# A change to a kernel

A Trainium2 kernel in raw Bass. Each change is traced through the code before it is run; then its result is given, and at the end why.

## The inputs

From the reference program:

~~~python
kernel_name = 'mk_metaformer_d1_conv_nchw256_r4_6d8907'
~~~

The reference program's inputs, by name, type and shape:

~~~text
x: float32 [32, 64, 56, 56]
L0_conv_move1_bias: float32 [64]
L0_conv_w3: float32 [64, 64, 3, 3]
L0_conv_bn1_gamma: float32 [64]
L0_conv_bn1_beta: float32 [64]
L0_conv_bn1_mean: float32 [64]
L0_conv_bn1_var: float32 [64]
L0_conv_prelu1_move: float32 [64]
L0_conv_prelu1_slope: float32 [64]
L0_conv_prelu1_bias: float32 [64]
L0_conv_move2_bias: float32 [64]
L0_conv_w_pw: float32 [64, 64, 1, 1]
L0_conv_bn2_gamma: float32 [64]
L0_conv_bn2_beta: float32 [64]
L0_conv_bn2_mean: float32 [64]
L0_conv_bn2_var: float32 [64]
L0_conv_prelu2_move: float32 [64]
L0_conv_prelu2_slope: float32 [64]
L0_conv_prelu2_bias: float32 [64]
L0_ffn_gate_w: float32 [64, 8]
L0_ffn_gate_b: float32 [8]
L0_ffn_w1: float32 [8, 64, 256]
L0_ffn_b1: float32 [8, 256]
L0_ffn_w2: float32 [8, 256, 64]
L0_ffn_b2: float32 [8, 64]
~~~

## The kernel

This version passes the check below. Parts that the changes do not touch are left out, as marked.

~~~python
import concourse.bass as bass
from concourse import mybir
from contextlib import ExitStack
def metaformer_kernel(nc, x, move1, w3, g1, be1, mu1, va1, pm1, ps1, pb1, move2, w_pw,
                      g2, be2, mu2, va2, pm2, ps2, pb2, gate_w, gate_b, w1, b1, w2, b2, out):
    fp32, bf16 = mybir.dt.float32, mybir.dt.bfloat16
    i32, u32 = mybir.dt.int32, mybir.dt.uint32
    ALU, ACT, AX = mybir.AluOpType, mybir.ActivationFunctionType, mybir.AxisListType
    ds = bass.ds
    IMAGES, C, H, W = x.shape
    E, _, F = w1.shape
    HW = H * W
    PAIRS = IMAGES // 2
    P = 2 * C
# ... lines 15 to 17 left out
    NCH = H // CHUNK_ROWS
    CW = CHUNK_ROWS * W
    TILES = -(-HW // P)
    LAST = HW - (TILES - 1) * P
    SLOTS = 2 * TILES
    assert 2 * LAST == P
    GROUP = 4
    RGROUP = 3
    NG = -(-TILES // RGROUP)
    ME = 2 * E
    GW = P + 2 * E
    HP, WP = H + 2, W + 2
    TAPS = 9
    XBUF, ZBUF = 4, 3
    GATE, TOKEN, KIND = C, C + 1, C + 2
    UNIT = C + 3
    PLACE = 4
    WIDE = 3 * C
    SUPER = 256
    SUB = SUPER // P
    TP = TOKENS // 2
    GROUPS = E * (E + 1) // 2
# ... lines 40 to 44 left out
    PACK = 1 << (HW + SUPER).bit_length()
    MID = 128
    assert NSUP - MID <= 256 and PACK * NSUP < 1 << 24
    HC = F // C
# ... lines 49 to 52 left out
    STRIDE = 12
    LOAD_AT, STORE_AFTER, ADD_AT, LAG = 63, 19, 62, 13
# ... lines 55 to 60 left out
    PIECES = (13, 12)
    assert sum(PIECES) == TILES and PIECES[0] * GROUPS + GROUPS <= 512
    FILL_ROW, OPEN_ROW = 32, 64
    KROWS = OPEN_ROW + 1
    piece_at = [sum(PIECES[:q]) for q in range(len(PIECES))]
    NPIECE = len(PIECES)
# ... lines 67 to 83 left out
    PJ = 28
    PP = HW // PJ
# ... lines 86 to 88 left out
    with ctx:
        def sb(name, shape, dt=fp32):
            return ctx.enter_context(nc.sbuf_tensor(name, shape, dt))
        def sem(name):
            return ctx.enter_context(nc.semaphore(name))
# ... lines 94 to 103 left out
        X = sb("X", [P, XBUF * HW])
# ... lines 105 to 120 left out
        var2, r0, ra, rb, rst = (sb(n, [P, SLOTS]) for n in ("var2", "r0", "ra", "rb", "rst"))
        mx, imin, ssum, prob, posn = (
            sb(n, [P, SLOTS]) for n in ("mx", "imin", "ssum", "prob", "posn"))
        rowid, newid, part, own, smaller, larger, swapped, group = (
            sb(n, [P, TILES]) for n in ("rowid", "newid", "part", "own", "smaller", "larger", "swapped", "group"))
        rowi, parti, owni = (sb(n, [P, TILES], i32) for n in ("rowi", "parti", "owni"))
        onegroup = sb("onegroup", [P, TILES, GROUPS], bf16)
        rowsel2 = sb("rowsel2", [P, PIECES[0], GROUPS])
        onenew = sb("onenew", [P, TILES, GROUPS], bf16)
        tile_tot2 = sb("tile_tot2", [KROWS, GROUPS], bf16)
        fill, opened, grown, upto, jump, every = (
            sb(n, [P, GROUPS]) for n in ("fill", "opened", "grown", "upto", "jump", "every"))
        addi = sb("addi", [P, GROUPS], i32)
        newb = sb("newb", [P, GROUPS], bf16)
        used = sb("used", [P, 1])
# ... lines 136 to 139 left out
        rowsel = sb("rowsel", [P, SLOTS, E])
        onehot = sb("onehot", [P, SLOTS, E], bf16)
        tile_tot = sb("tile_tot", [SLOTS, E], bf16)
        idx = sb("idx", [P, 2, TILES], u32)
        base = sb("base", [P, E])
        tokf = sb("tokf", [P, TILES])
# ... lines 146 to 151 left out
        ones = sb("ones", [P, P], bf16)
        earlier = sb("earlier", [SLOTS, SLOTS], bf16)
# ... lines 154 to 156 left out
        at_tile = sb("at_tile", [P, 2 * TILES - 1], bf16)
        gw2 = sb("gw2", [P, E])
        gb = sb("gb", [P, E])
        WB = sb("WB", [P, TAPS + 1, P], bf16)
        W3 = part_of(X2, P, C * TAPS)
        ABSW = part_of(X2, P, C * TAPS)
        SW = part_of(X2, P, TAPS + 1, P)
# ... lines 164 to 167 left out
        NPAR = len(PARAMS)
        PROWS = NPAR + E * HC + E
# ... lines 170 to 174 left out
        RTH = RT.rearrange("p r j (h w) -> p r j h w", h=2)
        XT = part_of(X, P, 2, SUPER)
        HB = part_of(X, P, 2, HC, SUPER)
        WR = part_of(X, P, RING, WCOLS)
        YS = part_of(X, P, 2, SUPER)
# ... lines 180 to 187 left out
        RX = ROWS[:].rearrange("p a k r -> p (a k r)")
        kinds = part_of(N2S, 1, NSUP)
        bank = [ctx.enter_context(nc.psum_tensor(f"bank{n}", [P, 512], fp32)) for n in range(8)]
        CEN, VARP, CONV, PW, SPREAD, PRE = bank[0], bank[1], bank[2:4], bank[4], bank[5], bank[7]
        second = [g > 0 and group_slot[g] == group_slot[g - 1] for g in range(NG)]
        ROWP = [PRE if second[g] else bank[6] for g in range(NG)]
        TOT0, SUM0 = SLOTS * E, SLOTS * E + E
        TOT2, SUM2 = SUM0 + E, PIECES[0] * GROUPS
# ... lines 196 to 236 left out
        s_rs = sem("row_std")
        s_sh = sem("logits_shifted")
        s_ex = sem("exponentials")
        s_oh = sem("onehot_ready")
# ... lines 241 to 247 stand in the diff
        s_t2 = sem("group_tile_totals")
        s_t2c = sem("group_totals_copied")
        s_pq = sem("group_prefix_ready")
        s_pv = sem("group_prefix_read")
        s_x2s = [sem(f"block_stored_{j}") for j in range(NCH)]
        s_rr = sem("rows_routed")
        s_sl = sem("rows_scaled")
# ... lines 255 to 277 left out
        s_past = sem("waits_passed")
        s_out = [sem("out_even_stored"), sem("out_odd_stored")]
        block = ctx.enter_context(nc.Block())
# ... lines 281 to 287 stand in the diff
            if isinstance(count, int) and count <= 0:
                return
            eng.wait_ge(s, count)
# ... lines 291 to 302 left out
        class Pair:
            def __init__(self, n, odd):
                self.n, self.odd = n, odd
            def x(self, c=0, width=HW):
                return ds((self.n % XBUF) * HW + c, width)
            def z(self, c=0, width=CW):
                return ds((self.n % ZBUF) * HW + c, width)
        def software_pipeline(eng, stage, constants=None):
            def run(i, odd):
# ... lines 312 to 318 stand in the diff
            for i in range(-1, 4):
                run(i, i % 2)
            with eng.Fori(0, PAIRS // 2 - 3) as n:
                run(n * 2 + 4, 0)
                run(n * 2 + 5, 1)
            for i in range(PAIRS - 2, PAIRS + 1):
                run(i, i % 2)
        def hidden(q):
            return (bank[2][:, 0:SUPER], bank[3][:, 0:SUPER], bank[2][:, SUPER:2 * SUPER], bank[4][:, 0:SUPER])[q]
        def image_bank(odd, g):
            return bank[1] if (odd + g) % 2 == 0 else bank[6]
        def units(p):
            return ROWS[:, p.odd].rearrange("p k (u w) -> p k u w", w=UNIT)
# ... lines 332 to 342 left out
        def _(pool):
# ... lines 344 to 349 left out
            for t, v in ((ident, 0.0), (pick_var, 0.0), (pick_bc, 0.0), (upper, 1.0), (ones, 1.0),
                         (earlier, 1.0), (PAD, 0.0), (row_weights, 0.0), (at_tile, 0.0), (earlier2, 0.0)):
# ... lines 352 to 356 left out
            step(pool.affine_select(out=ident[:], in_=ident[:], compare_op=ALU.not_equal, fill=1.0,
                                    base=0, pattern=[[-1, P]], channel_multiplier=1))
            step(pool.affine_select(out=center[:], in_=center[:], compare_op=ALU.not_equal, fill=1.0 - 1.0 / C,
                                    base=0, pattern=[[-1, P]], channel_multiplier=1))
            step(pool.affine_select(out=upper[:], in_=upper[:], compare_op=ALU.is_ge, fill=0.0,
                                    base=0, pattern=[[1, P]], channel_multiplier=-1))
            step(pool.affine_select(out=earlier[:], in_=earlier[:], compare_op=ALU.is_gt, fill=0.0,
                                    base=0, pattern=[[1, SLOTS]], channel_multiplier=-1))
            for h in range(2):
                part = pick_var[h * C:h * C + C]
# ... lines 367 to 383 left out
            step(pool.affine_select(out=earlier2[0:TILES, :], in_=earlier2[0:TILES, :], compare_op=ALU.is_gt, fill=0.0,
                                    base=0, pattern=[[1, TILES]], channel_multiplier=-1))
            step(pool.iota(SPARES[:].rearrange("p r j -> p (r j)"), pattern=[[PLACE * P, RING * SUB]], base=0,
                           channel_multiplier=PLACE, allow_small_or_imprecise_dtypes=True))
# ... lines 388 to 390 left out
            for h in range(2):
                b = slice(h * C, h * C + C)
                first, last = biases[b, :, :, h], par[b, NPAR + E * HC:PROWS]
                for e in range(E):
                    g, m, k = slice(group_at[e], group_at[e + 1]), E - e, 3 * (h * E + e)
                    pool.tensor_copy(BB[b, g, 0:KT], first[:, e:e + 1, :].to_broadcast([C, m, KT])).then_inc(s_bb, 1)
# ... lines 397 to 399 left out
                    pool.tensor_copy(BB[b, g, 2 * KT], last[:, e:E] if h else last[:, e:e + 1].to_broadcast([C, m])).then_inc(s_bb, 1)
                    pool.wait_ge(s_bb, k + 3)
            def add_block(p, j):
                wait_apart(pool, s_q2, p.n * NCH + j + 1)
                wait_apart(pool, s_x2s[j], p.n * 16)
                old = next(g for g in range(NG) if last_chunk[g] >= j and (g + 1) * RGROUP * P >= (j + 1) * CW
                           or g == NG - 1)
                wait(pool, s_tr, (p.n - 1) * NG + old + 1)
                pool.tensor_tensor(X2[:, j * CW:(j + 1) * CW], Z[:, p.z(j * CW)], X[:, p.x(j * CW, CW)],
                                   ALU.add).then_inc(s_x2, 1)
            def scatter_tiles(p, first, end):
                for k in range(first, end):
                    m = P if k < TILES - 1 else LAST
                    pool.indirect_dma_start(
                        rows, bass.IndirectOffsetOnAxis(ap=idx[0:m, p.odd, k:k + 1], axis=0),
                        ROWS[0:m, p.odd, k, :], None).then_inc(s_sc[p.odd][k // RGROUP], 16)
            def one_pass(con, rou, sca):
                for c in range(NCH):
# ... lines 418 to 429 stand in the diff
            for i in range(4):
                run(i, i % 2)
            with pool.Fori(0, PAIRS // 2 - 2) as n_i:
                run(n_i * 2 + 4, 0)
                run(n_i * 2 + 5, 1)
            for i in range(PAIRS, PAIRS + 2):
# ... lines 436 to 445 left out
        def _(sp):
            def load(p):
                sp.dma_start(X[:, p.x()], x_v[ds(p.n, 1)].rearrange("a p m -> (a p) m")).then_inc(s_x[p.odd], 16)
            load(Pair(0, 0))
# ... lines 450 to 457 left out
            sp.dma_start(gb[:, :], gate_b.rearrange("(a e) -> a e", a=1).to_broadcast([P, E])).then_inc(s_gate, 16)
            def load_block(q, odd):
                if isinstance(q, int) and q == 0:
                    for j in range(NCH):
                        sp.wait_ge(s_x2s[j], 16 * PAIRS)
                sp.dma_start(RX[:, odd * HW:odd * HW + HW], x2d[ds(q, 1)].rearrange("a p m -> (a p) m")).then_inc(s_rx[odd], 16)
# ... lines 464 to 477 left out
            def group_weights(e):
                g, m = slice(group_at[e], group_at[e + 1]), E - e
                sp.dma_start(wtab[g, 0:C, 0:F], w1[e:e + 1].to_broadcast([m, C, F])).then_inc(s_wtab, 16)
                sp.dma_start(wtab[g, C:P, 0:F], w1[e:E]).then_inc(s_wtab, 16)
                for t in range(KT):
                    rest = w2[e:E, t * P:(t + 1) * P, :]
                    for h, part in ((0, rest[0:1].to_broadcast([m, P, C])), (1, rest)):
                        at = W2_AT + (h * KT + t) * C
                        sp.dma_start(wtab[g, :, at:at + C], part).then_inc(s_wtab, 16)
# ... lines 487 to 501 left out
            for k in range(2):
                for g in range(NG):
                    sp.wait_ge(s_sc[k][g], 16 * scatters[g] * (PAIRS // 2))
            first_rows = row_pairs[0:NSUP * SUPER, :].rearrange("(b r) c -> r c b", r=SUPER)
            sp.dma_start(kinds[:, :], first_rows[0, KIND:KIND + 1, :], allow_slow_non_contiguous=True).then_inc(s_kind, 16)
            def load_rows(k, u):
                sp.dma_start(RT[:, u], row_pairs[ds(k * SUPER, SUPER), :].rearrange("(p j) c -> p j c", j=SUB)).then_inc(s_rt[u], 16)
# ... lines 509 to 515 left out
            def results_back(q, odd):
                last = LOAD_AT - LAG + odd * STRIDE
                for u in range(RING):
                    wait_apart(sp, s_back[u], (q - odd) * (SIDE * 16 * SUB // RING // 2) + ((last - u) // RING + 1) * (16 * SUB))
# ... lines 520 to 534 left out
            def store3(q, odd):
                wait(sp, s_c3, NG3 * (q + 1))
                sp.dma_start(out_v[ds(q, 1)].rearrange("a p m -> (a p) m"),
                             RX[:, odd * HW:odd * HW + HW]).then_inc(s_out[odd], 16)
# ... lines 539 to 564 left out
            for k in range(2):
                sp.wait_ge(s_out[k], 16 * PAIRS // 2)
        @block.tensor
        def _(pe):
            mm = nc.tensor.matmul
            pe.wait_ge(s_fill, FILLS)
            def parameters():
                pe.wait_ge(s_setstep, 1)
                nc.tensor.transpose(PRE[0:P, 0:PROWS], prow[:, :], ident[0:PROWS, 0:PROWS]).then_inc(s_setp, 1)
            def sign_weights():
                pe.wait_ge(s_gate, 48)
                mm(PW[:, GATE_AT:GATE_AT + E], center[:, :], gw2[:, :], start=True, stop=True)
                pe.wait_ge(s_sgn, 4)
                for t0 in range(0, TAPS + 1, GROUP):
                    bk = (CONV[0], CONV[1], PW)[t0 // GROUP]
                    for t in range(t0, min(t0 + GROUP, TAPS + 1)):
                        last = nc.tensor.transpose(bk[:, (t - t0) * P:(t - t0 + 1) * P], SW[:, t, :], ident[:, :])
                    last.then_inc(s_setp, 1)
            def bias_row():
                pe.wait_ge(s_gw, 1)
                mm(PRE[0:KROWS, 0:GW], col(CB).to_broadcast([P, KROWS]), row_weights[:, :],
                   start=True, stop=True).then_inc(s_setp, 1)
            def center_chunk(cen, c, alone):
                wait(pe, s_sq, cen.n * NCH + c - alone)
                mm(centered(c, alone)[:, 0:CW], center[:, :], X[:, cen.x(c * CW, CW)],
# ... lines 590 to 596 left out
            def group_piece(p, q):
                n, k0 = PIECES[q], piece_at[q]
                pe.wait_ge(s_t2c, p.n + 1)
                wait(pe, s_pv, p.n * NPIECE + q)
                if q == 0:
                    mm(PRE[:, SUM2:SUM2 + GROUPS], ones[0:TILES, :], tile_tot2[0:TILES, :], start=True, stop=True)
                mm(PRE[:, 0:n * GROUPS], upper[:, :], onegroup[:, k0:k0 + n, :].rearrange("p k g -> p (k g)"),
                   start=True, stop=False)
                for k in range(n):
                    last = mm(PRE[:, k * GROUPS:(k + 1) * GROUPS],
# ... lines 607 to 613 stand in the diff
                    norm, jn = (nor, c - 1) if c else (con, NCH - 1)
                    for_rows, rows_slot = (con, c) if c >= 2 else (rou, c + NCH)
                    if cen and c == 0:
                        wait(pe, s_x[cen.odd], (cen.n - cen.odd) * 8 + 16)
                        center_chunk(cen, 0, alone)
                    if con:
                        wait(pe, s_s1, con.n * NCH + min(c + 2, NCH))
                        wait(pe, s_z1, con.n * NCH + c - 1)
                        for t in range(TAPS):
                            dy, dx = t // 3, t % 3
                            last = mm(CONV[(con.odd + c) % 2][:, 0:CW], WB[:, t, :],
# ... lines 625 to 643 stand in the diff
                        wait(pe, s_xn, norm.n * NCH + jn)
                        mm(SPREAD[:, 0:CW], pick_bc[:, jn, :], RSTD1[:, :], start=True, stop=True).then_inc(s_bc, 1)
                    if late:
                        pe.wait_ge(s_s2, late.n * NCH + j + 1)
                        wait(pe, s_z2, late.n * NCH + j)
                        mm(PW[:, 0:CW], WB[:, TAPS, :], S2[:, (late.odd + j) % 2, :], start=True, stop=True).then_inc(s_pw, 1)
                    if for_rows:
                        for g in range(NG):
                            if group_slot[g] != rows_slot:
                                continue
# ... lines 654 to 660 stand in the diff
                                pe.wait_ge(s_br, 1)
                            m = len(group_tiles[g])
                            mm(ROWP[g][:, 0:m * GW], ones[0:KROWS, :], biasrow[:, 0:m, :].rearrange("p k w -> p (k w)"),
                               start=True, stop=False)
                            for k in group_tiles[g]:
                                at = k % RGROUP * GW
                                last = mm(ROWP[g][:, at:at + GW], X2[:, k * P:(k + 1) * P],
# ... lines 668 to 676 stand in the diff
                        by_expert = PRE[:, 0:SLOTS * E].rearrange("p (s e) -> p e s", e=E)
                        for e in range(E):
                            last = mm(by_expert[:, e, :], tile_tot[:, e:e + 1].to_broadcast([SLOTS, P]), earlier[:, :],
                                      start=False, stop=e == E - 1)
                        last.then_inc(s_pf, 1)
                    if cen:
                        if c < NCH - 1:
                            center_chunk(cen, c + 1, alone)
                        pe.wait_ge(s_sq, cen.n * NCH + c + 1)
                        if c == 0:
# ... lines 687 to 693 stand in the diff
            def super_pass(k, ring, t=True, l1=True, l2=True, back=True):
                if t:
                    u = (ring + 1) % RING
                    wait(pe, s_rt[u], (k + 1 - u) * (32 // RING) + 32)
                    wait_apart(pe, s_xt, k + 1)
                    for d in range(SUB):
                        for h in range(2):
                            last = mm(PT[h * C:h * C + C, d * P:(d + 1) * P], RTH[:, u, d, h, 0:C], ident[:, :],
                                      start=True, stop=True)
                    last.then_inc(s_pt, 1)
                if l1:
# ... lines 705 to 707 left out
                    for q in range(HC):
                        b = slice(q % 2 * C, q % 2 * C + C)
                        mm(hidden(q), WR[b, ring, q // 2 * P:(q // 2 + 1) * P], XT[b, ring % 2, :],
                           start=True, stop=True).then_inc(s_h, 1)
                if l2:
# ... lines 713 to 716 left out
                    for q in range(HC):
                        h = q % 2
                        at = W2_AT + (h * KT + q // 2) * C
                        last = mm(YT[h * C:h * C + C, 0:SUPER], WR[:, b, at:at + C], HB[:, b % 2, q, :],
                                  start=q < 2, stop=q >= HC - 2)
                    last.then_inc(s_y, 1)
                if back:
# ... lines 724 to 726 left out
                    for d in range(SUB):
                        last = nc.tensor.transpose(YB[:, d * P:(d + 1) * P], YS[:, b, d * P:(d + 1) * P], ident[:, :])
                    last.then_inc(s_yb, 1)
# ... lines 730 to 732 left out
            def image_group(q, odd, g):
# ... lines 734 to 736 left out
                for j in range(GROUP):
                    t = (g * GROUP + j) * P
                    last = nc.tensor.transpose(image_bank(odd, g)[:, j * PP:(j + 1) * PP], T3(odd)[:, t:t + P], ident[0:PP, 0:PP])
                last.then_inc(s_t3, 1)
# ... lines 741 to 756 left out
            for q in range(2 * ROUNDS, PAIRS):
# ... lines 758 to 760 left out
        def _(act):
            A = nc.scalar.activation
# ... lines 763 to 767 left out
            A(ABSP[:, :], WPW[:, :], ACT.Abs).then_inc(s_absw, 1)
            act.wait_ge(s_zero, 1)
            for h in range(2):
# ... lines 771 to 777 stand in the diff
                    for_rows, rows_slot = (con, c) if c >= 2 else (rou, c + NCH)
                    if nor and c == 0:
                        act.wait_ge(s_v1, nor.n + 1)
                        A(RA1[:, :], VAR1[:, :], ACT.Abs_reciprocal_sqrt).then_inc(s_sd1, 1)
                    if cen:
                        act.wait_ge(s_cen, cen.n * NCH + c + 1)
                        wait_apart(act, s_x2, (cen.n - ZBUF) * NCH + c + 1)
                        src = centered(c, not (nor or con))[:, 0:CW]
                        A(Z[:, cen.z(c * CW)], src, ACT.Copy).then_inc(s_xc, 1)
                        wait(act, s_vp, cen.n * NCH + c - 1)
                        A(SQ[:, (cen.odd + c) % 2, :], src, ACT.Square).then_inc(s_sq, 1)
                        if not (nor or con) and c == 2:
                            act.wait_ge(s_setstep, VAR_STEP)
                            A(col(TS, 2), col(TA, 2), ACT.Abs_reciprocal_sqrt).then_inc(s_setsd, 1)
                    if nor and c == 0:
                        wait_apart(act, s_sd1, nor.n + 1)
                        A(RB1[:, :], RA1[:, :], ACT.Square).then_inc(s_nw, 1)
                    if con:
                        wait_apart(act, s_z1, con.n * NCH + c + 1)
                        A(N1[:, c % 2, :], Z[:, con.z(c * CW)], ACT.Relu, bias=col(NB1P), scale=-1.0).then_inc(s_n1, 1)
# ... lines 798 to 806 left out
                    if con:
                        wait_apart(act, s_q1, con.n * NCH + c + 1)
                        A(S2[:, (con.odd + c) % 2, :], Z[:, con.z(c * CW)], ACT.Sign, bias=col(SG2)).then_inc(s_s2, 1)
                    if rou and c == 2:
                        act.wait_ge(s_rv, rou.n + 1)
                        A(r0[:, :], var2[:, :], ACT.Abs_reciprocal_sqrt).then_inc(s_rs, 1)
# ... lines 813 to 820 stand in the diff
                        for g in range(NG):
                            if group_slot[g] != rows_slot:
                                continue
# ... lines 824 to 831 left out
                            A(units(for_rows)[:, g * RGROUP:g * RGROUP + n, 0:2, 0:C],
# ... lines 833 to 835 left out
            software_pipeline(act, one_pass, s_const)
            PT, YT = bank[0], bank[5]
            def super_pass(k, ring, t=True, h=True, y=True, wide=True):
                if t:
# ... lines 840 to 842 left out
                    A(XT[:, b, :], PT[:, 0:SUPER], ACT.Copy).then_inc(s_xt, 1)
                if h:
                    wait(act, s_y, k - 1)
                    for q in (1, 0, 2):
                        wait(act, s_h, HC * k + (2 if q == 1 else HC - 1))
                        at = B1_AT + q % 2 * KT + q // 2
                        last = A(HB[:, ring % 2, q, :], hidden(q), ACT.Relu, bias=WR[:, ring, at:at + 1])
                    last.then_inc(s_ha, 1)
# ... lines 851 to 870 left out
        def _(dve):
# ... lines 872 to 930 left out
            rest, low = part16(rowsel), part16(cand)
            dve.wait_ge(s_setp, 5)
            step(V.memset(biasrow[:], 0.0))
            step(V.tensor_copy(high, PRE[0:KROWS, 0:GW]))
            step(V.tensor_tensor(rest, PRE[0:KROWS, 0:GW], high, ALU.subtract))
            step(V.tensor_copy(middle, rest))
            step(V.tensor_tensor(low, rest, middle, ALU.subtract))
            for r, piece in ((0, high), (FILL_ROW, middle), (OPEN_ROW, low)):
                step(V.tensor_copy(biasrow[r:r + 1], piece[r:r + 1].unsqueeze(1).to_broadcast([1, RGROUP, GW])))
            dve.sem_inc(s_br, 1)
            over = lambda ap, m: ap.unsqueeze(1).to_broadcast([P, SLOTS, m])
            spread = lambda ap: ap.unsqueeze(2).to_broadcast([P, SLOTS, E])
            images = lambda ap: ap.rearrange("p (h k) -> p k h", h=2)
            def route(p, c):
                r = [ROUTE_AT[c]]
                def op(ins, s=None):
                    if s is not None:
                        ins.then_inc(s, 1)
                        return
                    r[0] += 1
                    ins.then_inc(s_route, 1)
                    wait(dve, s_route, p.n * NROUTE + r[0])
# ... lines 953 to 955 left out
                if c == 1:
# ... lines 957 to 959 left out
                    op(V.scalar_tensor_tensor(out=rst[:], in0=rb[:], scalar=1.5, in1=r0[:], op0=ALU.add, op1=ALU.mult))
                    V.tensor_tensor(logit[:], LOGS[:, p.odd], spread(rst[:]), ALU.mult).then_inc(s_lr, 1)
                    dve.wait_ge(s_lr, p.n + 1)
# ... lines 963 to 1063 stand in the diff
                    for_rows, rows_slot = (con, c) if c >= 2 else (rou, c + NCH)
                    first = nor and c == 0
                    if first:
                        wait(dve, s_vp, (nor.n + 1) * NCH)
                        V.tensor_scalar(VAR1[:, :], VARP[0:2 * NCH, 0:CW], EPS_C, None, ALU.add).then_inc(s_v1, 1)
                    if con:
                        dve.wait_ge(s_cv, con.n * NCH + c + 1)
                        z = Z[:, con.z(c * CW)]
                        V.scalar_tensor_tensor(out=z, in0=CONV[(con.odd + c) % 2][:, 0:CW], scalar=col(S_), in1=z,
                                               op0=ALU.mult, op1=ALU.add).then_inc(s_z1, 1)
                    if norm:
                        dve.wait_ge(s_bc, norm.n * NCH + jn + 1)
# ... lines 1076 to 1085 stand in the diff
                    if late:
                        dve.wait_ge(s_pw, late.n * NCH + j + 1)
                        z = Z[:, late.z(j * CW)]
                        V.scalar_tensor_tensor(out=z, in0=PW[:, 0:CW], scalar=col(S_ + 1), in1=z,
                                               op0=ALU.mult, op1=ALU.add).then_inc(s_z2, 1)
                    if con:
                        dve.wait_ge(s_n1, con.n * NCH + c + 1)
                        z = Z[:, con.z(c * CW)]
                        V.scalar_tensor_tensor(out=z, in0=N1[:, c % 2, :], scalar=col(OM1), in1=z,
                                               op0=ALU.mult, op1=ALU.add).then_inc(s_q1, 1)
                    if first:
                        wait(dve, s_nw, nor.n * 2 + 2)
# ... lines 1098 to 1105 stand in the diff
                        V.scalar_tensor_tensor(out=z, in0=N2[:, j % 2, :], scalar=col(OMS), in1=z,
                                               op0=ALU.mult, op1=ALU.add).then_inc(s_q2, 1)
                    if for_rows:
# ... lines 1109 to 1119 stand in the diff
                    wait(dve, s_h, HC * k + HC)
                    wait(dve, s_y, k - 1)
                    q = HC - 1
                    at = B1_AT + q % 2 * KT + q // 2
                    V.tensor_scalar(HB[:, ring % 2, q, :], hidden(q), WR[:, ring, at:at + 1],
                                    0.0, ALU.add, ALU.max).then_inc(s_hb, 1)
                if fin:
# ... lines 1127 to 1135 left out
                    gstep(V.tensor_tensor(Y2[:].rearrange("p j (h c) -> p j h c", h=2),
                                          YB[:, 0:SUB * P].rearrange("p (j h c) -> p j h c", j=SUB, h=2),
                                          RTH[:, u, :, :, GATE:GATE + 1].to_broadcast([P, SUB, 2, C]), ALU.mult))
                    V.tensor_tensor(PAIRNO[:, u, :], RT[:, u, :, TOKEN], SPARES[:, u, :], ALU.max)
                    V.tensor_scalar(FINITE[:], Y2[:], 0.0, 0.0, ALU.mult, ALU.is_equal)
                    gstep(V.tensor_scalar(SGN[:], Y2[:], 0.0, None, ALU.is_gt))
                    gstep(V.scalar_tensor_tensor(out=SGN[:], in0=Y2[:], scalar=0.0, in1=SGN[:], op0=ALU.is_lt, op1=ALU.subtract))
# ... lines 1143 to 1145 left out
            def add_group(q, odd, g):
# ... lines 1147 to 1149 left out
                part = RX[:, odd * HW:odd * HW + HW].rearrange("p (t j) -> p j t", j=PJ)[:, g * GROUP:(g + 1) * GROUP, :]
                V.scalar_tensor_tensor(out=part, in0=image_bank(odd, g)[:, 0:GROUP * PP].rearrange("p (j t) -> p j t", t=PP),
                                       scalar=col(CB), in1=part, op0=ALU.add, op1=ALU.add).then_inc(s_c3, 1)
# ... lines 1153 to 1188 left out
~~~

## The check

Each version is built for the chip and then run in the instruction-level simulator with its race detector on. The run must end, and the outputs must be finite and agree with the reference within bounds. A version can fail by a data race, a semaphore race, a deadlock, NaN or inf, wrong values, a read of memory that it has not written, or a refusal by the build. The simulator fills memory that was never written with NaN and refuses most reads of bytes that still belong to an earlier tile.

## Change 1, to the kernel above

~~~diff
--- before.py
+++ after.py
@@ -241,7 +241,6 @@
         s_tt = sem("tile_totals")
         s_of = sem("tile_offsets")
         s_pf = sem("prefix_ready")
-        s_pb = sem("prefix_read")
         s_og = sem("group_onehot_ready")
         s_ng = sem("new_blocks_ready")
         s_nb = sem("new_blocks_selected")
@@ -281,7 +280,8 @@
         FILLS = 26
         GATE_AT = 3 * P
         VAR_STEP = 3
-        ROUTE_AT = (0, 0, 5, 14, 14, 17, 17, 23, 31)
+        ROUTE_AT = (0, 0, 5, 7, 8, 11, 12, 14, 14, 14, 15, 17, 17, 18, 24, 24, 27, 31)
+        SLICES = 5
         NROUTE = ROUTE_AT[-1]
         GSTEPS = 4
         def wait(eng, s, count):
@@ -312,7 +312,7 @@
                 pick = lambda k: Pair(i + k, (odd + k) % 2)
                 static = isinstance(i, int)
                 ok = lambda k: not static or 0 <= i + k < PAIRS
-                stage(*(pick(k) if ok(k) else None for k in (2, 1, 0, -1)))
+                stage(*(pick(k) if ok(k) else None for k in (2, 1, 0, -1, -2)))
             run(-2, 0)
             if constants:
                 eng.wait_ge(constants, 1)
@@ -418,12 +418,12 @@
                     late, j = (con, c - 1) if c else (rou, NCH - 1)
                     if late:
                         add_block(late, j)
-                    if sca:
-                        if c == 0:
+                    if sca and c:
+                        if c == 1:
                             wait_apart(pool, s_rr, sca.n + 1)
                             wait_apart(pool, s_rw, sca.n + 1)
                             wait_apart(pool, s_pad, sca.n * 16 + 16)
-                        scatter_tiles(sca, c * TILES // NCH, (c + 1) * TILES // NCH)
+                        scatter_tiles(sca, (c - 1) * TILES // (NCH - 1), c * TILES // (NCH - 1))
             def run(i, odd):
                 pick = lambda k: Pair(i + k, (odd + k) % 2) if not isinstance(i, int) or 0 <= i + k < PAIRS else None
                 one_pass(pick(0), pick(-1), pick(-2))
@@ -607,7 +607,7 @@
                               earlier2[:, k0 + k:k0 + k + 1].to_broadcast([KROWS, P]), tile_tot2[:, :],
                               start=False, stop=k == n - 1)
                 last.then_inc(s_pq, 1)
-            def one_pass(cen, nor, con, rou):
+            def one_pass(cen, nor, con, rou, old):
                 alone = not (nor or con)
                 for c in range(NCH):
                     late, j = (con, c - 1) if c else (rou, NCH - 1)
@@ -625,19 +625,8 @@
                                       S1[:, con.odd, c * CHUNK_ROWS + dy:(c + 1) * CHUNK_ROWS + dy, dx:dx + W],
                                       start=t == 0, stop=t == TAPS - 1)
                         last.then_inc(s_cv, 1)
-                    if rou and c == 4:
-                        pe.wait_ge(s_oh, rou.n + 1)
-                        for e in range(E):
-                            last = mm(PRE[0:SLOTS, TOT0 + e:TOT0 + e + 1], onehot[:, :, e], ones[:, 0:1],
-                                      start=True, stop=True)
-                        last.then_inc(s_tt, 1)
-                    if rou and c == 5:
-                        pe.wait_ge(s_og, rou.n + 1)
-                        pe.wait_ge(s_pb, rou.n + 1)
-                        for k in range(TILES):
-                            last = mm(PRE[0:TILES, TOT2:TOT2 + GROUPS], at_tile[:, TILES - 1 - k:2 * TILES - 1 - k],
-                                      onegroup[:, k, :], start=k == 0, stop=k == TILES - 1)
-                        last.then_inc(s_t2, 1)
+                    if rou and c == 6:
+                        group_piece(rou, 0)
                     if norm:
                         if c == 1:
                             pe.wait_ge(s_r1, norm.n + 1)
@@ -654,7 +643,7 @@
                             wait(pe, s_x2, for_rows.n * NCH + last_chunk[g] + 1)
                             before = [b for b in range(g) if second[b] == second[g]]
                             if second[g] and not before:
-                                wait(pe, s_rr, for_rows.n)
+                                wait(pe, s_pv, for_rows.n * NPIECE)
                             else:
                                 wait(pe, s_st, for_rows.n * NG + (before[-1] + 1 if before else 0))
                             if g == 0 and isinstance(for_rows.n, int) and for_rows.n == 0:
@@ -668,9 +657,12 @@
                                           row_weights[:, :], start=False, stop=k == group_tiles[g][-1])
                             last.then_inc(s_tr, 1)
                     if rou and c == 5:
-                        group_piece(rou, 0)
-                    if rou and c == 4:
+                        pe.wait_ge(s_og, rou.n + 1)
                         pe.wait_ge(s_of, rou.n + 1)
+                        for k in range(TILES):
+                            last = mm(PRE[0:TILES, TOT2:TOT2 + GROUPS], at_tile[:, TILES - 1 - k:2 * TILES - 1 - k],
+                                      onegroup[:, k, :], start=k == 0, stop=k == TILES - 1)
+                        last.then_inc(s_t2, 1)
                         mm(PRE[:, SUM0:SUM0 + E], ones[0:SLOTS, :], tile_tot[:, :], start=True, stop=True)
                         mm(PRE[:, 0:SLOTS * E], upper[:, :], onehot[:].rearrange("p s e -> p (s e)"),
                            start=True, stop=False)
@@ -687,7 +679,13 @@
                             wait(pe, s_v1, cen.n)
                         mm(VARP[0:2 * NCH, 0:CW], pick_var[:, c, :], SQ[:, (cen.odd + c) % 2, :],
                            start=c == 0, stop=c == NCH - 1).then_inc(s_vp, 1)
-                    if rou and c == 5:
+                    if rou and c == 4:
+                        pe.wait_ge(s_oh, rou.n + 1)
+                        for e in range(E):
+                            last = mm(PRE[0:SLOTS, TOT0 + e:TOT0 + e + 1], onehot[:, :, e], ones[:, 0:1],
+                                      start=True, stop=True)
+                        last.then_inc(s_tt, 1)
+                    if rou and c == 6:
                         group_piece(rou, 1)
             software_pipeline(pe, one_pass, s_const)
             PT, YT, YB = bank[0], bank[5], bank[7]
@@ -771,7 +769,7 @@
                 b = slice(h * C, h * C + C)
                 A(SW[b, 0:TAPS, b], W3[b, :].rearrange("o (i t) -> o t i", t=TAPS), ACT.Sign).then_inc(s_sgn, 1)
                 A(SW[b, TAPS, b], WPW[b, :], ACT.Sign).then_inc(s_sgn, 1)
-            def one_pass(cen, nor, con, rou):
+            def one_pass(cen, nor, con, rou, old):
                 for c in range(NCH):
                     late, j = (con, c - 1) if c else (rou, NCH - 1)
                     norm, jn = (nor, c - 1) if c else (con, NCH - 1)
@@ -813,8 +811,8 @@
                     if rou and c == 3:
                         act.wait_ge(s_sh, rou.n + 1)
                         A(expo[:], shifted[:], ACT.Exp).then_inc(s_ex, 1)
-                    if rou and c == 4:
-                        act.wait_ge(s_sl, rou.n + 1)
+                    if rou and c == 6:
+                        wait(act, s_sl, (rou.n + 1) * SLICES)
                         A(units(rou)[:, :, 2, 0:C], units(rou)[:, :, 0, 0:C], ACT.Copy).then_inc(s_rw, 1)
                     if for_rows:
                         r, odd = for_rows.n, for_rows.odd
@@ -963,101 +961,118 @@
                     op(V.tensor_tensor(logit[:], logit[:], over(gb[:, :], E), ALU.add))
                     op(V.tensor_reduce(mx[:], logit[:], AX.X, ALU.max))
                     op(V.tensor_tensor(shifted[:], logit[:], spread(mx[:]), ALU.subtract), s_sh)
-                    both = units(p)[:, :, 0:2, 0:C]
-                    V.tensor_tensor(both, both, images(rst[:]).unsqueeze(3).to_broadcast([P, TILES, 2, C]), ALU.mult).then_inc(s_sl, 1)
                 if c == 2:
                     dve.wait_ge(s_sh, p.n + 1)
                     op(V.scalar_tensor_tensor(out=cand[:], in0=shifted[:], scalar=0.0, in1=over(iota8[:, :], E),
                                               op0=ALU.is_ge, op1=ALU.mult))
                     op(V.tensor_reduce(imin[:], cand[:], AX.X, ALU.min))
+                if c == 3:
                     op(V.tensor_tensor(onehot[:], over(iota8[:, :], E), spread(imin[:]), ALU.is_equal))
                     V.memset(onehot[LAST:P, TILES - 1, :], 0.0)
                     op(V.memset(onehot[LAST:P, SLOTS - 1, :], 0.0), s_oh)
+                if c == 4:
                     V.tensor_tensor(smaller[:], imin[:, 0:TILES], imin[:, TILES:SLOTS], ALU.min)
                     V.tensor_tensor(swapped[:], imin[:, 0:TILES], imin[:, TILES:SLOTS], ALU.is_gt)
                     op(V.tensor_tensor(larger[:], imin[:, 0:TILES], imin[:, TILES:SLOTS], ALU.max))
                     op(V.scalar_tensor_tensor(out=group[:], in0=smaller[:], scalar=1.0, in1=smaller[:], op0=ALU.add, op1=ALU.mult))
                     op(V.scalar_tensor_tensor(out=group[:], in0=group[:], scalar=-0.5, in1=larger[:], op0=ALU.mult, op1=ALU.add))
+                if c == 5:
                     op(V.tensor_tensor(onegroup[:], iota_group[:, :].unsqueeze(1).to_broadcast([P, TILES, GROUPS]),
                                        group[:, :].unsqueeze(2).to_broadcast([P, TILES, GROUPS]), ALU.is_equal))
                     op(V.memset(onegroup[LAST:P, TILES - 1, :], 0.0), s_og)
+                if c == 6:
                     dve.wait_ge(s_ex, p.n + 1)
                     op(V.tensor_reduce(ssum[:], expo[:], AX.X, ALU.add))
                     op(V.reciprocal(prob[:], ssum[:]))
-                if c == 3:
+                if c == 7:
                     dve.wait_ge(s_tt, p.n + 1)
                     op(V.tensor_copy(tile_tot[:, :], PRE[0:SLOTS, TOT0:TOT0 + E]), s_of)
-                if c == 4:
-                    dve.wait_ge(s_pf, p.n + 1)
-                    op(V.tensor_tensor(rowsel[:], PRE[:, 0:SLOTS * E].rearrange("p (s e) -> p s e", e=E),
-                                       over(base[:, :], E), ALU.add))
-                    op(V.tensor_tensor(base[:, :], base[:, :], PRE[:, SUM0:SUM0 + E], ALU.add), s_pb)
-                    op(V.tensor_tensor(rowsel[:], rowsel[:], onehot[:], ALU.mult))
-                    op(V.tensor_reduce(posn[:], rowsel[:], AX.X, ALU.add))
+                if c == 8:
                     three = lambda ap: ap.unsqueeze(2).to_broadcast([P, TILES, 3])
                     V.tensor_scalar(units(p)[:, :, :, KIND].bitcast(i32), three(group[:, :]), float(GROUPS), None, ALU.add)
                     V.tensor_tensor(units(p)[:, :, :, TOKEN], three(tokf[:, :]), three(swapped[:, :]), ALU.subtract)
+                if c == 9:
+                    dve.wait_ge(s_pf, p.n + 1)
+                    dve.wait_ge(s_t2, p.n + 1)
+                    op(V.tensor_tensor(rowsel[:], PRE[:, 0:SLOTS * E].rearrange("p (s e) -> p s e", e=E),
+                                       over(base[:, :], E), ALU.add))
+                    V.tensor_tensor(base[:, :], base[:, :], PRE[:, SUM0:SUM0 + E], ALU.add)
+                    V.tensor_copy(tile_tot2[FILL_ROW:FILL_ROW + 1, :], fill[FILL_ROW:FILL_ROW + 1, :])
+                    V.tensor_scalar(tile_tot2[OPEN_ROW:KROWS, :], opened[OPEN_ROW:KROWS, :], -float(MID), None, ALU.add)
+                    op(V.tensor_copy(tile_tot2[0:TILES, :], PRE[0:TILES, TOT2:TOT2 + GROUPS]), s_t2c)
+                if c == 10:
+                    op(V.tensor_tensor(rowsel[:], rowsel[:], onehot[:], ALU.mult))
+                    op(V.tensor_reduce(posn[:], rowsel[:], AX.X, ALU.add))
+                def piece(q):
+                    n, k = PIECES[q], slice(piece_at[q], piece_at[q] + PIECES[q])
+                    dve.wait_ge(s_pq, p.n * NPIECE + q + 1)
+                    op(V.tensor_tensor(rowsel2[:, 0:n, :], PRE[:, 0:n * GROUPS].rearrange("p (k g) -> p k g", g=GROUPS),
+                                       onegroup[:, k, :], ALU.mult), s_pv)
+                def piece_rows(q):
+                    n, k = PIECES[q], slice(piece_at[q], piece_at[q] + PIECES[q])
+                    dve.wait_ge(s_pv, p.n * NPIECE + q + 1)
+                    op(V.tensor_reduce(rowid[:, k], rowsel2[:, 0:n, :], AX.X, ALU.add))
+                if c == 11:
+                    dve.wait_ge(s_pq, p.n * NPIECE + 1)
+                    V.tensor_tensor(grown[:], fill[:], PRE[:, SUM2:SUM2 + GROUPS], ALU.add)
+                    piece(0)
+                if c == 12:
+                    piece_rows(0)
+                if c == 13:
+                    piece(1)
+                    piece_rows(1)
+                    op(V.tensor_scalar(addi[:], grown[:], -1.0, None, ALU.add))
+                    op(V.tensor_scalar(addi[:], addi[:], SUPER.bit_length() - 1, None, ALU.arith_shift_right))
+                    op(V.tensor_tensor_scan(upto[:], every[:], addi[:], used[:, 0:1], ALU.mult, ALU.add))
+                    op(V.scalar_tensor_tensor(out=newb[:], in0=upto[:], scalar=-float(MID), in1=addi[:],
+                                              op0=ALU.add, op1=ALU.subtract), s_ng)
+                    V.scalar_tensor_tensor(out=fill[:], in0=addi[:], scalar=-float(SUPER), in1=grown[:],
+                                           op0=ALU.mult, op1=ALU.add)
+                    V.tensor_copy(used[:], upto[:, GROUPS - 1:GROUPS])
+                    V.tensor_scalar(tokf[:], tokf[:], float(PLACE * HW), None, ALU.add)
+                    op(V.scalar_tensor_tensor(out=jump[:], in0=upto[:], scalar=-1.0, in1=opened[:],
+                                              op0=ALU.add, op1=ALU.subtract))
+                    op(V.scalar_tensor_tensor(out=jump[:], in0=addi[:], scalar=0.0, in1=jump[:],
+                                              op0=ALU.is_gt, op1=ALU.mult))
+                    V.tensor_tensor(opened[:], opened[:], jump[:], ALU.add)
+                if c == 14:
+                    dve.wait_ge(s_ng, p.n + 1)
+                    op(V.tensor_tensor(onenew[:], onegroup[:], newb[:, :].unsqueeze(1).to_broadcast([P, TILES, GROUPS]),
+                                       ALU.mult), s_nb)
                     V.scalar_tensor_tensor(out=units(p)[:, :, 0:2, GATE], in0=images(posn[:]), scalar=float(CAPACITY),
                                            in1=images(prob[:]), op0=ALU.is_lt, op1=ALU.mult)
                     V.scalar_tensor_tensor(out=units(p)[:, :, 2, GATE], in0=posn[:, 0:TILES], scalar=float(CAPACITY),
                                            in1=prob[:, 0:TILES], op0=ALU.is_lt, op1=ALU.mult)
-                if c == 5:
-                    dve.wait_ge(s_t2, p.n + 1)
-                    V.tensor_copy(tile_tot2[FILL_ROW:FILL_ROW + 1, :], fill[FILL_ROW:FILL_ROW + 1, :])
-                    V.tensor_scalar(tile_tot2[OPEN_ROW:KROWS, :], opened[OPEN_ROW:KROWS, :], -float(MID), None, ALU.add)
-                    op(V.tensor_copy(tile_tot2[0:TILES, :], PRE[0:TILES, TOT2:TOT2 + GROUPS]), s_t2c)
-                if c >= 6:
-                    q = c - 6
-                    n, k = PIECES[q], slice(piece_at[q], piece_at[q] + PIECES[q])
-                    dve.wait_ge(s_pq, p.n * NPIECE + q + 1)
-                    if q == 0:
-                        V.tensor_tensor(grown[:], fill[:], PRE[:, SUM2:SUM2 + GROUPS], ALU.add)
-                    op(V.tensor_tensor(rowsel2[:, 0:n, :], PRE[:, 0:n * GROUPS].rearrange("p (k g) -> p k g", g=GROUPS),
-                                       onegroup[:, k, :], ALU.mult), s_pv)
-                    dve.wait_ge(s_pv, p.n * NPIECE + q + 1)
-                    op(V.tensor_reduce(rowid[:, k], rowsel2[:, 0:n, :], AX.X, ALU.add))
-                    if q == 0:
-                        op(V.tensor_scalar(addi[:], grown[:], -1.0, None, ALU.add))
-                        op(V.tensor_scalar(addi[:], addi[:], SUPER.bit_length() - 1, None, ALU.arith_shift_right))
-                        op(V.tensor_tensor_scan(upto[:], every[:], addi[:], used[:, 0:1], ALU.mult, ALU.add))
-                        op(V.scalar_tensor_tensor(out=newb[:], in0=upto[:], scalar=-float(MID), in1=addi[:],
-                                                  op0=ALU.add, op1=ALU.subtract), s_ng)
-                        V.scalar_tensor_tensor(out=fill[:], in0=addi[:], scalar=-float(SUPER), in1=grown[:],
-                                               op0=ALU.mult, op1=ALU.add)
-                        V.tensor_copy(used[:], upto[:, GROUPS - 1:GROUPS])
-                        V.tensor_scalar(tokf[:], tokf[:], float(PLACE * HW), None, ALU.add)
-                        op(V.scalar_tensor_tensor(out=jump[:], in0=upto[:], scalar=-1.0, in1=opened[:],
-                                                  op0=ALU.add, op1=ALU.subtract))
-                        op(V.scalar_tensor_tensor(out=jump[:], in0=addi[:], scalar=0.0, in1=jump[:],
-                                                  op0=ALU.is_gt, op1=ALU.mult))
-                        V.tensor_tensor(opened[:], opened[:], jump[:], ALU.add)
-                    if q == 1:
-                        dve.wait_ge(s_ng, p.n + 1)
-                        op(V.tensor_tensor(onenew[:], onegroup[:], newb[:, :].unsqueeze(1).to_broadcast([P, TILES, GROUPS]),
-                                           ALU.mult), s_nb)
-                    if q == NPIECE - 1:
-                        op(V.tensor_scalar(rowi[:], rowid[:], float(PACK * MID), None, ALU.add))
-                        V.tensor_scalar(owni[:], rowi[:], PACK.bit_length() - 1, None, ALU.arith_shift_right)
-                        op(V.tensor_scalar(parti[:], rowi[:], PACK - 1, None, ALU.bitwise_and))
-                        dve.wait_ge(s_nb, p.n + 1)
-                        op(V.tensor_reduce(newid[:], onenew[:], AX.X, ALU.add))
-                        op(V.scalar_tensor_tensor(out=newid[:], in0=newid[:], scalar=float(MID - 1), in1=owni[:],
-                                                  op0=ALU.add, op1=ALU.subtract))
-                        op(V.scalar_tensor_tensor(out=newid[:], in0=parti[:], scalar=float(SUPER + 1), in1=newid[:],
-                                                  op0=ALU.is_ge, op1=ALU.mult))
-                        op(V.tensor_tensor(own[:], owni[:], newid[:], ALU.add))
-                        op(V.scalar_tensor_tensor(out=part[:], in0=own[:], scalar=float(SUPER), in1=parti[:],
-                                                  op0=ALU.mult, op1=ALU.add))
-                        V.scalar_tensor_tensor(out=idx[:, p.odd, :], in0=part[:], scalar=float(PLACE), in1=swapped[:],
-                                               op0=ALU.mult, op1=ALU.subtract).then_inc(s_rr, 1)
+                if c == 15:
+                    op(V.tensor_scalar(rowi[:], rowid[:], float(PACK * MID), None, ALU.add))
+                    V.tensor_scalar(owni[:], rowi[:], PACK.bit_length() - 1, None, ALU.arith_shift_right)
+                    op(V.tensor_scalar(parti[:], rowi[:], PACK - 1, None, ALU.bitwise_and))
+                    dve.wait_ge(s_nb, p.n + 1)
+                    op(V.tensor_reduce(newid[:], onenew[:], AX.X, ALU.add))
+                if c == 16:
+                    op(V.scalar_tensor_tensor(out=newid[:], in0=newid[:], scalar=float(MID - 1), in1=owni[:],
+                                              op0=ALU.add, op1=ALU.subtract))
+                    op(V.scalar_tensor_tensor(out=newid[:], in0=parti[:], scalar=float(SUPER + 1), in1=newid[:],
+                                              op0=ALU.is_ge, op1=ALU.mult))
+                    op(V.tensor_tensor(own[:], owni[:], newid[:], ALU.add))
+                    op(V.scalar_tensor_tensor(out=part[:], in0=own[:], scalar=float(SUPER), in1=parti[:],
+                                              op0=ALU.mult, op1=ALU.add))
+                    V.scalar_tensor_tensor(out=idx[:, p.odd, :], in0=part[:], scalar=float(PLACE), in1=swapped[:],
+                                           op0=ALU.mult, op1=ALU.subtract).then_inc(s_rr, 1)
                 assert r[0] == ROUTE_AT[c + 1]
+            def scale_rows(p, i):
+                k = slice(i * TILES // SLICES, (i + 1) * TILES // SLICES)
+                n = k.stop - k.start
+                both = units(p)[:, k, 0:2, 0:C]
+                V.tensor_tensor(both, both, images(rst[:])[:, k].unsqueeze(3).to_broadcast([P, n, 2, C]),
+                                ALU.mult).then_inc(s_sl, 1)
             def row_squares(p, g):
                 dve.wait_ge(s_st, p.n * NG + g + 1)
                 n = len(group_tiles[g])
                 V.tensor_reduce(SSQ[:, p.odd, :].rearrange("p (h k) -> p k h", h=2)[:, g * RGROUP:g * RGROUP + n, :],
                                 SQR[:, (p.odd * NG + g) % 2, 0:n, :].rearrange("p k (h c) -> p k h c", h=2),
                                 AX.X, ALU.add).then_inc(s_ss, 1)
-            def one_pass(cen, nor, con, rou):
+            def one_pass(cen, nor, con, rou, old):
                 for c in range(NCH):
                     late, j = (con, c - 1) if c else (rou, NCH - 1)
                     norm, jn = (nor, c - 1) if c else (con, NCH - 1)
@@ -1076,10 +1091,12 @@
                         dve.wait_ge(s_xc, norm.n * NCH + jn + 1)
                         z = Z[:, norm.z(jn * CW)]
                         V.tensor_tensor(z, z, SPREAD[:, 0:CW], ALU.mult).then_inc(s_xn, 1)
-                    if rou and c == 2:
-                        route(rou, 0)
-                    if rou and c == 6:
-                        route(rou, 7)
+                    if old and c == 0:
+                        route(old, 14)
+                    if rou and c >= 2:
+                        route(rou, {2: 0, 3: 2, 4: 5, 5: 8, 6: 11}[c])
+                    if rou and c == 5:
+                        scale_rows(rou, 4)
                     if first:
                         wait(dve, s_nw, nor.n * 2 + 1)
                         V.tensor_tensor(RB1[:, :], RB1[:, :], VAR1[:, :], ALU.mult).then_inc(s_nw, 1)
@@ -1098,8 +1115,12 @@
                         wait(dve, s_bc, nor.n * NCH)
                         V.scalar_tensor_tensor(out=RSTD1[:, :], in0=RB1[:, :], scalar=-3.0, in1=RA1[:, :],
                                                op0=ALU.add, op1=ALU.mult).then_inc(s_r1, 1)
-                    if rou and c in (3, 4, 5):
-                        route(rou, {3: 2, 4: 3, 5: 5}[c])
+                    if old and c == 0:
+                        route(old, 15)
+                    if rou and c >= 3:
+                        route(rou, {3: 3, 4: 6, 5: 9, 6: 12}[c])
+                    if rou and c == 4:
+                        scale_rows(rou, 1)
                     if late:
                         dve.wait_ge(s_n2, late.n * NCH + j + 1)
                         z = Z[:, late.z(j * CW)]
@@ -1109,11 +1130,17 @@
                         for g in range(NG):
                             if group_slot[g] == rows_slot:
                                 row_squares(for_rows, g)
-                    if rou and c == 2:
-                        route(rou, 1)
-                    if rou and c in (4, 5):
-                        route(rou, {4: 4, 5: 6}[c])
+                    if old and c == 0:
+                        route(old, 16)
+                    if rou and c >= 2:
+                        route(rou, {2: 1, 3: 4, 4: 7, 5: 10, 6: 13}[c])
+                    if rou and c in (3, 4):
+                        scale_rows(rou, 0 if c == 3 else 2)
+                    if rou and c == 4:
+                        scale_rows(rou, 3)
             software_pipeline(dve, one_pass)
+            for c in (14, 15, 16):
+                route(Pair(PAIRS - 1, (PAIRS - 1) % 2), c)
             YB = bank[7]
             def super_pass(k, ring, h=True, fin=True):
                 if h:
~~~

### Trace

1. Hunks in order.
- `s_pb` is removed. `ROUTE_AT` grows to 18 entries and `SLICES = 5` is added.
- The pipeline passes a fifth pair, `old` (offset -2).
- Pool scatters in c=1..6 instead of 0..6 (`idx`, `ROWS`, `s_rr`, `s_rw`).
- PE: tile totals (`TOT0`, `s_tt`) move to the end of c=4. `TOT2`, `SUM0` and the prefix move to c=5. Pieces 0 and 1 move to c=6. The first second-group use of PRE (bank 7) waits on `s_pv`, not `s_rr`.
- ACT: the unit-2 copy moves to c=6, behind `s_sl` times 5.
- DVE: `route` is cut into stages 0..16; row scaling becomes five slices; stages 14..16 run in the next pass at c=0, with a tail for the last pair.

2. Constants. The names give C=64, P=128, TILES=25 and LAST=64, so HW=3136. The counts fit E=8: GROUPS=36, SLOTS=50. NCH is 7 by the c==6 uses. PRE columns: prefix 0..399, TOT0 400..407, SUM0 408..415, TOT2 416..451, SUM2 468..503; piece 0 covers 0..467, piece 1 covers 0..431.

3. Does every `assert r[0] == ROUTE_AT[c + 1]` hold? `op` counts only without a semaphore argument. Stage 1 is unchanged, 0 to 5. Then: stage 2 adds 2 (7); 3 adds 1 (8); 4 adds 3 (11); 5 adds 1 (12); 6 adds 2 (14); 7 and 8 add 0; 9 adds 1 (15); 10 adds 2 (17); 11 adds 0; 12 adds 1 (18); 13 adds one reduce, two `addi`, `upto` and two `jump` (24); 14 adds 0; 15 adds 3 (27); 16 adds 4 (31). All agree with the list.

4. Do `s_route` values stay monotone across passes? Pair n does 1..24 of its 31 as `rou`, then 25..31 at c=0 as `old`. Pair n+1 begins at c=2 of that pass. The threshold `p.n * NROUTE + r[0]` therefore matches issue order. At the end, run(PAIRS) handles `old`=PAIRS-2 and the appended loop finishes PAIRS-1. In run(1), `old` is None; run(2) has old=0.

5. PRE order in one pass. At c=4 PE waits `s_oh`, writes TOT0, increments `s_tt`. DVE stage 7 (c=4, last) copies it and increments `s_of`. At c=5 PE waits `s_og` and `s_of`, then writes TOT2, SUM0 and the prefix, ending in `s_pf`. DVE stage 9 waits `s_pf` and `s_t2` before reading, so no bank collision arises there. The next PE write is piece 0, behind `pe.wait_ge(s_t2c, p.n + 1)`.

6. Suspicion: with `s_pb` gone, can piece 0 overwrite SUM0 (inside 0..467) while the `base` add still reads it? The add carries no increment, but the `tile_tot2` copy carrying `s_t2c` comes later on DVE. The Trainium skill's Vector page says the next op starts only after the pipeline drains, with an exception for instructions not held; its warning is that this is not a visibility fence for written data. Here the hazard is a read finishing before a later op's completion, on an engine the PSUM page calls strict FIFO. Two unsignalled ops and a third with `s_t2c` follow the `base` read. The same reliance carries `fill` into `tile_tot2` for PE. Low residual doubt.

7. Accumulation bits: TOT2's group closes before SUM0's start. The prefix `start=True` clears the bits and sets 0..399, and `by_expert` adds on those columns only. SUM2 is one matmul ahead of piece 0's start; clearing bits leaves its data, as the PSUM page states. Its reader `grown` precedes `s_pv` of piece 0, and piece 1 waits for that value.

8. Does the `s_pv` wait of the second groups deadlock? If such a group sat at slot 6, `for_rows` would be `con`=rou+1 and the wait would need piece 1, issued later on PE. The `group_slot` definition is left out. Group ends 384(g+1) against chunks of 448 give last chunks 0,1,2,3,4,5,5,6,6; with slots 2..8 available and X2 chunk j added at c=j+1, slots last_chunk+2 make g=6 (slot 7) and g=8 (slot 8) the second groups. Those run at c=0 and c=1 as `rou`=n+1 and need 2(n+1), reached in stage 13 at the preceding c=6. No cycle, and no later DVE stage of pair n reads PRE.

9. Engine cycles at c=4..6. PE's c=4 end waits on `s_sq` from the head of ACT c=4, so `s_tt` arrives without DVE c=5. PE c=5 waits for stage 5 and stage 7, both at DVE c=4. PE c=6 piece 0 stands after the convolution and waits for stage 9 at DVE c=5; that needs only PE c=5. DVE at c=6 needs `s_cv` and then `s_bc`, and PE issues one before and one after piece 0. Stage 11 frees piece 1 at PE's c=6 end; stage 13 takes it. ACT c=6 waits for slice 5 of 5, issued at DVE c=5. No loop is formed.

10. Scaling: slices 0; 1,2,3; 4 at c=3, 4, 5 are tiles 0-4 up to 20-24. `images(rst)[:, k]` is [P,5,2] and broadcasts to [P,5,2,C]. `rst` was a counted and waited op. Five increments a pair meet `(rou.n + 1) * SLICES`, and the ACT copy follows all of them. GATE, TOKEN and KIND lie past column C-1, so they are disjoint from it.

11. Scatter: `sca` equals `old`. Pool c=1 waits `s_rr`, incremented at DVE c=0, so no inversion. Tiles go 0-3, 4-7, 8-11, 12-15, 16-19, 20-24: all 25 once. ACT refills the same parity of ROWS for con=n+2 from c=2; group 0 needs tiles 0-2 (pool c=1), group 1 tiles 3-5 (c=2), group 2 tiles 6-8 (c=3), each a step ahead of its refill. The guarding waits lie in left-out ACT lines, and the per-group semaphore totals are unchanged.

12. Values held into stages 14..16: `posn`, `prob`, `swapped`, `onegroup`, `newb` and `rowid` of pair n are read at c=0; pair n+1 rewrites them at c=4 or later. `tokf` is read in stage 8 and advanced in 13. `opened` and `fill` feed `tile_tot2` in 9 and change in 13. `rowsel2` is reused by piece 1 after the counted reduce of piece 0. `onehot` and `tile_tot` are rewritten only after `s_pf` of the earlier pair was waited for. `onenew` waits `s_ng`, and `newid` waits `s_nb`.

13. Weighing: no fault is established. The riskiest access is piece 0's write over SUM0, closed by `pe.wait_ge(s_t2c, p.n + 1)`; next is the weaker `s_pv` wait, closed by the second groups falling at c=0 and 1. The remaining doubt is in left-out slots and guards. The forecast is a pass.

Verdict before the run: it passes the check (chance of passing: 83 in 100).

### Result

The version passed the check. It also gave the right result on a Trainium2 chip.

## Why change 1 passed

A near version failed with a data race:

~~~text
PsumBankConflict: PSUM bank conflict (core 0): PE WRITE(bank7) and the earlier DVE READ(bank7) both use PSUM bank 7, partitions 0-31, and nothing orders them: the earlier instruction is DVE instruction #159 and engine PE is only synchronized with DVE instructions through #157.
Prior Instruction I-10232 : DVE TensorCopy wait:S[tile_totals]>=1 out=[dt.bfloat16@tile_tot_set:[[8, 50], [1, 8]]] in=[dt.float32@bank7_set+400:[[512, 50], [1, 8]]]  update:S[tile_offsets]++1
[cut]
~~~

From that version to this one:

~~~diff
--- before.py
+++ after.py
@@ -659,9 +659,9 @@
                     if rou and c == 5:
                         pe.wait_ge(s_og, rou.n + 1)
+                        pe.wait_ge(s_of, rou.n + 1)
                         for k in range(TILES):
                             last = mm(PRE[0:TILES, TOT2:TOT2 + GROUPS], at_tile[:, TILES - 1 - k:2 * TILES - 1 - k],
                                       onegroup[:, k, :], start=k == 0, stop=k == TILES - 1)
                         last.then_inc(s_t2, 1)
-                        pe.wait_ge(s_of, rou.n + 1)
                         mm(PRE[:, SUM0:SUM0 + E], ones[0:SLOTS, :], tile_tot[:, :], start=True, stop=True)
                         mm(PRE[:, 0:SLOTS * E], upper[:, :], onehot[:].rearrange("p s e -> p (s e)"),
~~~

The change puts PE's `TOT2` matmuls into the same c=5 block as the prefix, while DVE's stage 7 still has to read `TOT0` from PRE, which is `bank[7]`. The columns are disjoint (400..407 read, 416..451 written), but the bank and partitions 0-31 are shared. The PSUM page's rule decides: guard by bank × quadrant, not by address. The line that keeps it is `pe.wait_ge(s_of, rou.n + 1)` standing before the `for k in range(TILES)` loop, since `s_of` is incremented by that very copy.

In the near version the wait stood after the loop. The loop then had only `pe.wait_ge(s_og, rou.n + 1)` in front, and stage 5, which increments `s_og`, precedes stage 7 on DVE. The message names the pair's DVE side exactly: I-10232, a TensorCopy waiting `tile_totals`, reading `bank7_set+400`, updating `tile_offsets`. The PE side is a bank7 write; the diff moves the wait across the `TOT2` loop alone, so it is a `TOT2` matmul. PE was synchronized only through DVE #157, the reader being #159.

Later handovers of the bank are guarded likewise: `s_pf` and `s_t2` before stage 9, `s_t2c` before piece 0, `s_pv` before piece 1 and the next second group.

The trace in hindsight. The forecast was right. Step 5 decided it: PE "waits `s_og` and `s_of`, then writes TOT2", the order that the near version lacked, though the step did not say that `s_of` is the wait that matters for TOT2.

Step 7 stands: the last `TOT2` matmul is issued before the `SUM0` one, and the prefix and `by_expert` keep to columns 0..399.

Three steps hold slips that do not change the forecast. Step 1 says that `TOT2` moves to c=5; the removed lines had it at c=5 already, and it moves within that step. Step 8 has both second groups need 2(n+1) of `s_pv`; by `if second[g] and not before` only the first does, and the other waits for `s_st`. Step 12 says that the held values are rewritten at c=4 or later; `swapped` is rewritten in stage 4 at c=3, which is still after its last read at c=0.

Steps 8 and 11 rest on left-out lines: the `group_slot` definition and the ACT guards on ROWS. The pass settles in the simulator the doubt of step 6, the `base` read without its own increment, and the weaker `s_pv` wait of step 8; the chip gave the right result too.

To carry over. When a change moves a PE write into a PSUM bank that another engine still reads at other columns, check that PE is ordered after that read before the first write, for example by a wait on that reader's own increment or on that of a later compute instruction of the reader's engine, since the guard goes by bank and quadrant.
